# A change to a kernel

A Trainium2 kernel in raw Bass. Each change is traced through the code before it is run; then its result is given, and at the end why.

## The inputs

From the reference program:

~~~python
kernel_name = 'mk_macaron_d1_jaxref_r4_98a085'
_drawn_inputs = setup_inputs
def setup_inputs(seed: int=0):
    np.random.seed(seed)
    _w = jnp.asarray
    def _L0_attn_setup():
        import jax, jax.numpy as jnp
        import numpy as np
        B, T = (4, 512)
        D_MODEL = 256
        N_HEADS = 8
        HEAD_DIM = 64
        KV_LRANK = 64
        def _orthogonalize_per_head(w):
            chunks = w.reshape(N_HEADS, HEAD_DIM, D_MODEL)
            def ns(m):
                A = m @ m.T
                Bm = 1.5 * jnp.eye(HEAD_DIM, dtype=m.dtype) - 0.5 * A
                return Bm @ m
            return jax.vmap(ns)(chunks).reshape(w.shape)
        key = jax.random.key(seed)
        ks = jax.random.split(key, 6)
        def lin(k, out_dim, in_dim):
            bound = 1.0 / np.sqrt(in_dim)
            return jax.random.uniform(k, (out_dim, in_dim), jnp.float32, -bound, bound)
        Wq = _orthogonalize_per_head(lin(ks[0], N_HEADS * HEAD_DIM, D_MODEL))
        return {'x': jax.random.normal(ks[1], (B, T, D_MODEL), jnp.float32), 'Wq': Wq, 'Wkv_down': lin(ks[2], KV_LRANK, D_MODEL), 'Wk_up': lin(ks[3], N_HEADS * HEAD_DIM, KV_LRANK), 'Wv_up': lin(ks[4], N_HEADS * HEAD_DIM, KV_LRANK), 'Wo': lin(ks[5], D_MODEL, N_HEADS * HEAD_DIM)}
    _L0_attn_in = _L0_attn_setup()
    def _L0_ffn_setup():
        import jax, jax.numpy as jnp
        import numpy as np
        B, S, H, I, E = (2, 1024, 256, 128, 8)
        key = jax.random.key(seed)
        ks = jax.random.split(key, 5)
        scale_h = 1.0 / np.sqrt(H)
        scale_i = 1.0 / np.sqrt(I)
        return {'hidden_states': jax.random.normal(ks[0], (B, S, H), dtype=jnp.float32), 'gate_w': jax.random.normal(ks[1], (E, H), dtype=jnp.float32) * scale_h, 'w_gate': jax.random.normal(ks[2], (E, I, H), dtype=jnp.float32) * scale_h, 'w_up': jax.random.normal(ks[3], (E, I, H), dtype=jnp.float32) * scale_h, 'w_down': jax.random.normal(ks[4], (E, H, I), dtype=jnp.float32) * scale_i}
    _L0_ffn_in = _L0_ffn_setup()
    _d = {'L0_attn_x': _L0_attn_in['x'], 'L0_attn_Wq': _L0_attn_in['Wq'], 'L0_attn_Wkv_down': _L0_attn_in['Wkv_down'], 'L0_attn_Wk_up': _L0_attn_in['Wk_up'], 'L0_attn_Wv_up': _L0_attn_in['Wv_up'], 'L0_attn_Wo': _L0_attn_in['Wo'], 'L0_ffn_gate_w': _L0_ffn_in['gate_w'], 'L0_ffn_w_gate': _L0_ffn_in['w_gate'], 'L0_ffn_w_up': _L0_ffn_in['w_up'], 'L0_ffn_w_down': _L0_ffn_in['w_down']}
    _x0 = _d['L0_attn_x']
    _d['L0_attn_x'] = jax.random.normal(jax.random.fold_in(jax.random.key(seed), 1), (4, 1024, 256), dtype=_x0.dtype)
    del _x0
    return _d
def setup_inputs(seed=0):
    import zlib
    import numpy as np
    out = dict(_drawn_inputs(seed))
    spreads = {}
    factors = {'L0_attn_Wq': 3.989,
     'L0_attn_Wkv_down': 4.05,
     'L0_attn_Wk_up': 3.821,
     'L0_attn_Wv_up': 3.5,
     'L0_attn_Wo': 3.448}
    for name, (base, spread) in spreads.items():
        noise = np.random.default_rng([zlib.crc32(name.encode()), seed]).standard_normal(out[name].shape)
        drawn = base * np.exp(spread * noise) if base else spread * noise
        out[name] = jnp.asarray(drawn.astype(out[name].dtype))
    for name, factor in factors.items():
        out[name] = (out[name] * factor).astype(out[name].dtype)
    return out
~~~

## The kernel

This version passes the check below. Parts that the changes do not touch are left out, as marked.

~~~python
from contextlib import ExitStack
import concourse.bass as bass
from concourse import mybir
from concourse.alu_op_type import AluOpType as ALU
ACT = mybir.ActivationFunctionType
F32 = mybir.dt.float32
F32R = mybir.dt.float32r
I32 = mybir.dt.int32
AX_X = mybir.AxisListType.X
ds = bass.ds
P = 128
D = 256
DC = D // P
BATCH = 4
SEQ = 1024
TOK = BATCH * SEQ
NT = TOK // P
HEADS = 8
HD = 64
PAIRS = HEADS // 2
EXPERTS = 8
INNER = 128
SLOT_TILES = NT + EXPERTS
SLOTS = SLOT_TILES * P
EPS = 1e-5
SCALE = HD ** -0.5
HALF = 512
QT = SEQ // P
KT = SEQ // P
STEPS = 2 * KT
MAXES = 2 * QT * 2
LOADS = 4
RING = 4
A_STEPS = (5, 7)
def build(nc, x_in, gate_t, w_gu, w_dn, w_q, w_k, w_v, w_o_t, w_kvd, out):
    with ExitStack() as ctx:
        def sb(name, shape, dt=F32):
            return ctx.enter_context(nc.sbuf_tensor(name, shape, dt))
        sems = {}
        def sem(name):
            if name not in sems:
                sems[name] = ctx.enter_context(nc.semaphore(name))
            return sems[name]
        sorted_x = nc.dram_tensor("sorted_x", [SLOTS, D], F32, kind="Internal").ap()
        sorted_y = nc.dram_tensor("sorted_y", [SLOTS, D], F32, kind="Internal").ap()
# ... lines 46 to 48 left out
        keys = sb("keys", [P, 2, TOK], F32R)
# ... lines 50 to 53 left out
        q_shift = sb("q_shift", [P, 2, 2, SEQ], F32R)
        w_qk = sb("w_qk", [P, DC, PAIRS, P])
        w_vo = sb("w_vo", [P, PAIRS, D])
        ident = sb("ident", [P, P])
        before = sb("before", [P, P])
        ones = sb("ones", [P, P])
        gate_w = sb("gate_w", [P, DC, EXPERTS])
        kvd = sb("kvd", [P, DC, P])
# ... lines 62 to 78 left out
        def route_tmp(n):
            return arena_a[:, 6144 + n * 256:6144 + (n + 1) * 256].rearrange("p (t e) -> p t e", e=EXPERTS)
# ... lines 81 to 84 left out
        def take(n, w):
            a = take_at[0]
            take_at[0] += n * w
            return arena_b[:, a:a + n * w].rearrange("p (b n) -> p b n", b=n)
        q_raw, k_raw, v_raw, o_raw = take(PAIRS, D), take(PAIRS, HD), take(PAIRS, HD), take(PAIRS, D)
# ... lines 90 to 97 left out
        y_rows = take(RING, D)
        zeros = y_rows[:, 0, :]
        lat_f = arena_b[:, 4096:4096 + 2 * HALF].rearrange("p (b n) -> p b n", b=2)
        assert take_at[0] <= 8192
        ps = [ctx.enter_context(nc.psum_tensor(f"ps{i}", [P, 2, HALF], F32)) for i in range(3)]
        ps_o = ctx.enter_context(nc.psum_tensor("ps_o", [P, HALF], F32))
        ps_x = ctx.enter_context(nc.psum_tensor("ps_x", [P, HALF], F32))
        banks = [ps[i][:, j, :] for i in range(3) for j in range(2)] + [ps_o[:, :], ps_x[:, :]]
# ... lines 106 to 109 left out
        def x_tile(t):
            return x_res[:, ds(t * D, D)] if not isinstance(t, int) else x_res[:, t * D:(t + 1) * D]
        def each(eng, n, body):
            body(0, True)
            with eng.Fori(1, n) as i:
                body(i, False)
# ... lines 116 to 144 left out
        def act_transposed(act, tag, logits):
            def body(i, first):
                for k in range(2):
                    n = 2 * i + k
                    act.wait_ge(sem(f"row_turned_{tag}"), n + 1)
                    if logits:
                        if not first:
                            act.wait_ge(sem(f"logit_{tag}"), n - 1)
                        nc.scalar.activation(x_col[:, k, :], banks[k], ACT.Copy) \
                            .then_inc(sem(f"col_ready_{tag}"), 1)
                    else:
                        nc.scalar.activation(
                            xn_t[:, :, ds(n * 2 * P, 2 * P)].rearrange("p c (j n) -> p c j n", j=2),
                            banks[k].rearrange("p (j c n) -> p c j n", j=2, c=DC), ACT.Copy) \
                            .then_inc(sem(f"col_ready_{tag}"), 1)
            each(act, NT // 4, body)
        def dve_rows(dve, tag):
            def body(i, first):
                for k in range(2):
                    for j in range(2):
                        t = 4 * i + 2 * k + j
                        if not first and j == 0:
                            dve.wait_ge(sem(f"row_turned_{tag}"), 2 * i + k - 1)
                        nc.vector.tensor_scalar(x_row[:, k, j * D:(j + 1) * D], x_tile(t), st[:, 4, ds(t, 1)],
                                                st[:, 5, ds(t, 1)], ALU.mult, ALU.add) \
                            .then_inc(sem(f"row_ready_{tag}"), 1)
            each(dve, NT // 4, body)
# ... lines 172 to 176 left out
        def tile_stats(t, tag):
            nc.vector.bn_stats(stats[:, ds(t, 1), :], x_tile(t)).then_inc(sem(f"stats_{tag}"), 1)
        def dve_stats(dve, tag):
            if tag == "f1":
                for g in range(LOADS):
                    dve.wait_ge(sem(f"x_loaded{g}"), 16)
                    with dve.Fori(g * NT // LOADS, (g + 1) * NT // LOADS) as t:
                        tile_stats(t, tag)
            dve.wait_ge(sem(f"stats_{tag}"), NT)
            nc.vector.tensor_tensor(st[:, 0, :], stats[:, :, 1], stats[:, :, 4], ALU.add)
            link(nc.vector.tensor_tensor(st[:, 1, :], stats[:, :, 1], stats[:, :, 4], ALU.subtract))
            nc.vector.tensor_tensor(st[:, 2, :], stats[:, :, 2], stats[:, :, 5], ALU.add)
            link(nc.vector.tensor_tensor(st[:, 1, :], st[:, 1, :], st[:, 1, :], ALU.mult))
            link(nc.vector.tensor_scalar(st[:, 2, :], st[:, 2, :], 1.0 / D, EPS, ALU.mult, ALU.add))
            link(nc.vector.scalar_tensor_tensor(st[:, 2, :], st[:, 1, :], 0.25, st[:, 2, :], ALU.mult, ALU.add))
            nc.vector.tensor_copy(st[:, 1, :], st[:, 2, :]).then_inc(sem(f"var_{tag}"), 1)
            dve.wait_ge(sem(f"std_{tag}"), 1)
            link(nc.vector.reciprocal(st[:, 4, :], st[:, 3, :]))
            link(nc.vector.tensor_tensor(st[:, 1, :], st[:, 4, :], st[:, 4, :], ALU.mult))
            link(nc.vector.tensor_tensor(st[:, 1, :], st[:, 1, :], st[:, 2, :], ALU.mult))
            link(nc.vector.tensor_scalar(st[:, 1, :], st[:, 1, :], -0.5, 1.5, ALU.mult, ALU.add))
            link(nc.vector.tensor_tensor(st[:, 4, :], st[:, 4, :], st[:, 1, :], ALU.mult))
            link(nc.vector.scalar_tensor_tensor(st[:, 5, :], st[:, 0, :], -0.5, st[:, 4, :], ALU.mult, ALU.mult))
        def act_std(act, tag):
            act.wait_ge(sem(f"var_{tag}"), 1)
            nc.scalar.activation(st[:, 3, :], st[:, 1, :], ACT.Sqrt).then_inc(sem(f"std_{tag}"), 1)
        def dve_route(dve, tag):
# ... lines 204 to 260 left out
            dve.wait_ge(sem(f"tile_expert_{tag}"), 1)
        def pool_row0(pool, tag):
            row0 = arena_a[:, 6144 + 1400:6144 + 1400 + SLOT_TILES]
            pool.iota(row0, [[P, SLOT_TILES]], base=0, channel_multiplier=0,
                      allow_small_or_imprecise_dtypes=True).then_inc(sem(f"row0_{tag}"), 1)
        def pe_ranks(pe, tag):
            pe.wait_ge(sem(f"one_hot_{tag}"), 1)
            hot = route_tmp(0).rearrange("p t e -> p (t e)")
            nc.tensor.matmul(banks[3][:, 0:NT * EXPERTS], before[:, :], hot, start=True, stop=True) \
                .then_inc(sem(f"ranks_{tag}"), 1)
            nc.tensor.matmul(banks[4][:, 0:NT * EXPERTS], ones[:, :], hot, start=True, stop=True) \
                .then_inc(sem(f"ranks_{tag}"), 1)
        def act_exp_top(act, tag):
            act.wait_ge(sem(f"top_{tag}"), 1)
            nc.scalar.activation(st[:, 3, :], st[:, 7, :], ACT.Exp, scale=-1.0).then_inc(sem(f"exp_top_{tag}"), 1)
        def dve_scatter(dve, tag):
            def body(i, first):
                for k in range(RING):
                    t = RING * i + k
                    if not first:
                        dve.wait_ge(sem(f"scattered{k}_{tag}"), 16 * i)
                    nc.vector.tensor_copy(slot_now[:, k:k + 1], slots[:, ds(t, 1)]) \
                        .then_inc(sem(f"to_scatter_{tag}"), 1)
                    nc.vector.tensor_scalar(rows_out[:, k, :], x_tile(t), st[:, 4, ds(t, 1)], st[:, 5, ds(t, 1)],
                                            ALU.mult, ALU.add).then_inc(sem(f"to_scatter_{tag}"), 1)
            each(dve, NT // RING, body)
        def pool_scatter(pool, tag):
            pool.wait_ge(sem("zero_filled"), 16)
            for t in range(NT):
                k = t % RING
                pool.wait_ge(sem(f"to_scatter_{tag}"), 2 * (t + 1))
                pool.indirect_dma_start(sorted_x[:, :], bass.IndirectOffsetOnAxis(ap=slot_now[:, k:k + 1], axis=0),
                                        rows_out[:, k, :], None).then_inc(sem(f"scattered{k}_{tag}"), 16)
        def sp_experts(sp, tag):
            groups = SLOT_TILES // RING
            for k in range(RING):
                sp.wait_ge(sem(f"scattered{k}_{tag}"), 16 * (NT // RING))
            def load(i, first):
                for k in range(RING):
                    t = RING * i + k
                    row = t * P if first else sp.snap(t * P)
                    if not first:
                        sp.wait_ge(sem(f"in_turned_{tag}"), t - RING + 1)
                    sp.dma_start(rows_in[:, k, :], sorted_x[ds(row, P), :]).then_inc(sem(f"in{k}_{tag}"), 16)
            def store(i):
                for k in range(RING):
                    t = RING * i + k
                    row = t * P if isinstance(t, int) else sp.snap(t * P)
                    sp.wait_ge(sem(f"y_ready_{tag}"), t + 1)
                    sp.dma_start(sorted_y[ds(row, P), :], y_rows[:, k, :]).then_inc(sem(f"y_stored{k}_{tag}"), 16)
            load(0, True)
            with sp.Fori(1, groups) as i:
                load(i, False)
                store(i - 1)
            store(groups - 1)
        def old(t, n):
            return not isinstance(t, int) or t >= n
        def in_range(t):
            return not isinstance(t, int) or 0 <= t < SLOT_TILES
        def expert_tiles(eng, tile):
            groups = SLOT_TILES // RING
            for t in range(2 * RING):
                tile(t, t % RING)
            with eng.Fori(2, groups - 1) as i:
                for k in range(RING):
                    tile(RING * i + k, k)
            for t in range(SLOT_TILES - RING, SLOT_TILES + 2):
                tile(t, t % RING)
        def pe_experts(pe, tag):
            def turn(t, k):
                pe.wait_ge(sem(f"in{k}_{tag}"), 16 * (t // RING + 1) if isinstance(t, int) else (t - k) * 4 + 16)
                if old(t, 2):
                    pe.wait_ge(sem(f"in_copied_{tag}"), t - 1)
                for c in range(DC):
                    last = nc.tensor.transpose(banks[k % 2][:, c * P:(c + 1) * P], rows_in[:, k, c * P:(c + 1) * P],
                                               ident[:, :])
                last.then_inc(sem(f"in_turned_{tag}"), 1)
            def expert(t):
                return pe.value_load(tile_expert[0:1, ds(t, 1)], min_val=0, max_val=EXPERTS - 1)
            def gate_up(t, k):
                e = expert(t)
                pe.wait_ge(sem(f"in_copied_{tag}"), t + 1)
                if old(t, 2):
                    pe.wait_ge(sem(f"hid_{tag}"), t - 1)
                for c in range(DC):
                    last = nc.tensor.matmul(banks[2 + k % 2][:, 0:2 * INNER], rows_t[:, k % 2, c * P:(c + 1) * P],
                                            arena_a[:, ds(e * (DC * 2 * INNER) + c * 2 * INNER, 2 * INNER)],
                                            start=(c == 0), stop=(c == DC - 1))
                last.then_inc(sem(f"gate_up_{tag}"), 1)
            def turn_hidden(t, k):
                pe.wait_ge(sem(f"hid_{tag}"), t + 1)
                if old(t, 2):
                    pe.wait_ge(sem(f"hid_copied_{tag}"), t - 1)
                nc.tensor.transpose(banks[4 + k % 2][:, 0:P], hid[:, k % 2, :], ident[:, :]) \
                    .then_inc(sem(f"hid_turned_{tag}"), 1)
            def down(t, k):
                e = expert(t)
                pe.wait_ge(sem(f"hid_copied_{tag}"), t + 1)
                if old(t, 2):
                    pe.wait_ge(sem(f"y_ready_{tag}"), t - 1)
                nc.tensor.matmul(banks[6 + k % 2][:, 0:D], hid_t[:, k % 2, :], arena_a[:, ds(e * D + 4096, D)],
                                 start=True, stop=True).then_inc(sem(f"down_{tag}"), 1)
            def tile(t, k):
                if in_range(t):
                    gate_up(t, k)
                if in_range(t - 2):
                    down(t - 2, (k - 2) % RING)
                if in_range(t + 2):
                    turn(t + 2, (k + 2) % RING)
                if in_range(t - 1):
                    turn_hidden(t - 1, (k - 1) % RING)
            pe.wait_ge(sem(f"experts_loaded_{tag}"), 32)
            pe.wait_ge(sem(f"tile_expert_{tag}"), 1)
            turn(0, 0)
            turn(1, 1)
            expert_tiles(pe, tile)
        def act_experts(act, tag):
            def copy_in(t, k):
                act.wait_ge(sem(f"in_turned_{tag}"), t + 1)
                if old(t, 2):
                    act.wait_ge(sem(f"gate_up_{tag}"), t - 1)
                nc.scalar.activation(rows_t[:, k % 2, :], banks[k % 2][:, 0:D], ACT.Copy) \
                    .then_inc(sem(f"in_copied_{tag}"), 1)
            def silu(t, k):
                act.wait_ge(sem(f"gate_up_{tag}"), t + 1)
                if old(t, 2):
                    act.wait_ge(sem(f"hid_{tag}"), t - 1)
                nc.scalar.activation(silu_g[:, k % 2, :], banks[2 + k % 2][:, 0:INNER], ACT.Silu) \
                    .then_inc(sem(f"silu_{tag}"), 1)
            def tile(t, k):
                if in_range(t):
                    silu(t, k)
                if in_range(t + 2):
                    copy_in(t + 2, (k + 2) % RING)
            copy_in(0, 0)
            copy_in(1, 1)
            expert_tiles(act, tile)
        def dve_experts(dve, tag):
            def copy_hidden(t, k):
                dve.wait_ge(sem(f"hid_turned_{tag}"), t + 1)
                if old(t, 2):
                    dve.wait_ge(sem(f"down_{tag}"), t - 1)
                nc.vector.tensor_copy(hid_t[:, k % 2, :], banks[4 + k % 2][:, 0:P]) \
                    .then_inc(sem(f"hid_copied_{tag}"), 1)
            def gated(t, k):
                dve.wait_ge(sem(f"silu_{tag}"), t + 1)
                if old(t, 2):
                    dve.wait_ge(sem(f"hid_turned_{tag}"), t - 1)
                nc.vector.tensor_tensor(hid[:, k % 2, :], silu_g[:, k % 2, :], banks[2 + k % 2][:, INNER:2 * INNER],
                                        ALU.mult).then_inc(sem(f"hid_{tag}"), 1)
            def y_out(t, k):
                dve.wait_ge(sem(f"down_{tag}"), t + 1)
                if old(t, RING):
                    dve.wait_ge(sem(f"y_stored{k}_{tag}"), 16 * (t // RING) if isinstance(t, int) else (t - k) * 4)
                nc.vector.tensor_copy(y_rows[:, k, :], banks[6 + k % 2][:, 0:D]).then_inc(sem(f"y_ready_{tag}"), 1)
            def tile(t, k):
                if in_range(t - 2):
                    copy_hidden(t - 2, (k - 2) % RING)
                if in_range(t):
                    gated(t, k)
                if in_range(t - 2):
                    y_out(t - 2, (k - 2) % RING)
            expert_tiles(dve, tile)
        def pool_gather(pool, tag):
            for k in range(RING):
                pool.wait_ge(sem(f"y_stored{k}_{tag}"), 16 * (SLOT_TILES // RING))
            for t in range(NT):
                k = t % RING
                pool.wait_ge(sem(f"slot_back_{tag}"), t + 1)
                pool.indirect_dma_start(rows_out[:, k, :], None, sorted_y[:, :],
                                        bass.IndirectOffsetOnAxis(ap=slot_now[:, k:k + 1], axis=0)) \
                    .then_inc(sem(f"gathered{k}_{tag}"), 16)
# ... lines 433 to 458 left out
        def act_queries(act, slot, c, n):
            act.wait_ge(sem("q_made"), n + 1)
            for a in range(2):
                nc.scalar.activation(q_split[0:HD, slot, a, c * HALF:(c + 1) * HALF], ps_x[a * HD:(a + 1) * HD, :],
                                     ACT.Copy).then_inc(sem("q_hi"), 1)
        def dve_queries(dve, slot, c, n):
            for a in range(2):
# ... lines 466 to 476 left out
        def dve_max(dve, m, n):
            dve.wait_ge(sem("max_scores"), n + 1)
            nc.vector.tensor_reduce(maxes[:, m:m + 1], ps_m[m % 2], AX_X, ALU.max).then_inc(sem("max_taken"), 1)
        def dve_shift(dve, n, u):
            dve.wait_ge(sem("max_taken"), n)
            pairs = maxes[:, :].rearrange("p (q h) -> p q h", h=2)
            hi = shift_q[:, :].rearrange("p (a s q) -> p a s q", a=2, s=2)
            nc.vector.tensor_tensor(top_q[:, :], pairs[:, :, 0], pairs[:, :, 1], ALU.max) \
                .then_inc(sem("shift_top"), 1)
            dve.wait_ge(sem("shift_top"), u + 1)
            top = top_q[:, :].rearrange("p (a q) -> p a q", a=2)
            if not isinstance(u, int) or u > 0:
                dve.wait_ge(sem("shift_turned"), u)
            nc.vector.tensor_scalar(hi[:, :, 0, :].bitcast(F32R), top, -1.0, None, ALU.mult) \
                .then_inc(sem("shift_hi"), 1)
            dve.wait_ge(sem("shift_hi"), u + 1)
            nc.vector.scalar_tensor_tensor(hi[:, :, 1, :].bitcast(F32R), top, -1.0, hi[:, :, 0, :],
                                           ALU.mult, ALU.subtract).then_inc(sem("shift_lo"), 1)
        def pe_shift(pe, u):
            pe.wait_ge(sem("shift_lo"), u + 1)
            nc.tensor.transpose(ps_x[0:4 * QT, 0:P], shift_q[:, :], ident[:, :]).then_inc(sem("shift_turned"), 1)
        def act_shift(act, u, b=None, p=None):
            act.wait_ge(sem("shift_turned"), u + 1)
            if b is not None:
                act.wait_ge(sem(f"shift_placed{p % 2}"), 32 * (2 * b + p // 2 + 1))
            nc.scalar.activation(shift_t[:, :], ps_x[0:4 * QT, 0:P], ACT.Copy).then_inc(sem("shift_copied"), 1)
        def sp_shift(sp, slot, u):
            sp.wait_ge(sem("shift_copied"), u + 1)
            for a in range(2):
                sp.dma_start(q_shift[HD:HD + 2, slot % 2, a, :].bitcast(F32),
                             shift_t[2 * QT * a:2 * QT * (a + 1), :].bitcast(F32)).then_inc(sem(f"shift_placed{slot % 2}"), 16)
        def sp_queries(sp, slot):
            sp.dma_start(q_shift[0:HD, slot % 2, :, :].bitcast(F32), q_split[0:HD, slot, :, :].bitcast(F32)).then_inc(sem(f"q_copied{slot % 2}"), 16)
        def pe_latents(pe):
            def make(j):
# ... lines 512 to 529 left out
        def act_latents(act):
            for j in range(TOK // HALF):
                act.wait_ge(sem("lat_made"), j + 1)
                if j >= 2:
                    act.wait_ge(sem("lat_turned"), j - 1)
                nc.scalar.activation(lat_f[:, j % 2, :], banks[2 + j % 2], ACT.Copy).then_inc(sem("lat_f"), 1)
                nc.scalar.activation(keys[:, 0, j * HALF:(j + 1) * HALF], banks[2 + j % 2], ACT.Copy) \
                    .then_inc(sem("lat_hi"), 1)
        def dve_latents(dve):
            for j in range(TOK // HALF):
                cols = slice(j * HALF, (j + 1) * HALF)
                dve.wait_ge(sem("lat_hi"), j + 1)
                nc.vector.tensor_tensor(keys[0:HD, 1, cols], banks[2 + j % 2][0:HD, :],
                                        keys[0:HD, 0, cols].bitcast(F32), ALU.subtract).then_inc(sem("lat_lo"), 1)
                dve.wait_ge(sem("lat_turned"), j + 1)
                nc.vector.tensor_copy(latent[:, 4 * j:4 * j + 4, :],
                                      banks[4 + j % 2].rearrange("p (g n) -> p g n", g=4)[:, :, 0:HD]) \
                    .then_inc(sem("lat_rows"), 1)
        def max_at(s):
            return min(5 * s // 2, MAXES)
        STEP_B = PAIRS * STEPS
        SUM_B = PAIRS * 2 * (KT - 1)
        def pe_attention(pe):
# ... lines 553 to 562 left out
            pe.wait_ge(sem("batch_ready"), 48)
            pe.wait_ge(sem("keys_fill"), 1)
            pe.wait_ge(sem("q_fill"), 1)
            with pe.Fori(0, BATCH) as b:
                bn = (b + 1) % BATCH
# ... lines 568 to 584 left out
                def values(p, s):
                    c, kt = s // KT, s % KT
                    n = p * STEPS + s
                    pe.wait_ge(sem("exp_done"), STEP_B * b + n + 1)
                    if kt == 0 and p + c:
                        pe.wait_ge(sem("o_copied"), 2 * PAIRS * b + 2 * p + c)
                    for a in range(2):
                        src = prob_sum[:, c, a, :] if kt == 0 else prob[:, kt % 2, a, :]
                        last = nc.tensor.matmul(ps_o[a * HD:(a + 1) * HD, :], latent_now[:, kt, :], src,
                                                start=(kt == 0), stop=(kt == KT - 1))
                    last.then_inc(sem("valued"), 1)
                def turn_sum(p, c, a):
                    if a == 0:
                        pe.wait_ge(sem("summed"), SUM_B * b + (2 * p + c + 1) * (KT - 1))
                    if p + c + a:
                        pe.wait_ge(sem("denom"), 4 * PAIRS * b + 4 * p + 2 * c + a)
                    for g in range(4):
                        last = nc.tensor.transpose(ps_x[:, g * P:(g + 1) * P],
                                                   prob_sum[:, c, a, g * P:(g + 1) * P], ident[:, :])
                    last.then_inc(sem("sum_turned"), 1)
                def spread(p, c):
                    pe.wait_ge(sem("inv_denom"), 2 * PAIRS * b + 2 * p + c + 1)
                    for g in range(4):
                        for a in range(2):
                            last = nc.tensor.matmul(ps_x[a * HD:(a + 1) * HD, g * P:(g + 1) * P],
                                                    inv_denom[:, a, g:g + 1].to_broadcast([P, HD]), ident[:, :],
                                                    start=True, stop=True)
                    last.then_inc(sem("spread"), 1)
                for p in range(PAIRS):
                    wrap_m, wrap_a = p == PAIRS - 1, p >= PAIRS - 2
                    for s in range(STEPS):
                        todo = list(range(max_at(s), max_at(s + 1)))
                        def piece():
                            if todo:
                                m = todo.pop(0)
                                if m == 0:
                                    pe.wait_ge(sem("q_lo"), 4 * PAIRS * b + 4 * (p + 1) + 4)
                                pe_max(pe, (p + 1) % PAIRS, m, (bn if wrap_m else b) * SEQ,
                                       MAXES * PAIRS * b + MAXES * (p + 1) + m, False)
                        scores(p, s, 0)
# ... lines 625 to 630 left out
                        if p and s in (2, 3):
                            turn_sum(p - 1, 1, s - 2)
                        if p and s == 4:
                            spread(p - 1, 1)
                        if s in A_STEPS:
                            c = A_STEPS.index(s)
                            n = 2 * PAIRS * b + 2 * (p + 2) + c
                            pe.wait_ge(sem("q_lo"), 2 * n)
                            if p:
                                pe.wait_ge(sem("normed"), 2 * PAIRS * b + 2 * p)
                            pe_queries(pe, (p + 2) % PAIRS, c, (bn if wrap_a else b) * SEQ + c * HALF, n)
                        if s in (10, 11):
                            if s == 10:
                                pe.wait_ge(sem("q_lo"), 4 * PAIRS * b + 4 * (p + 3))
                            turn_sum(p, 0, s - 10)
                        if s == 12:
                            spread(p, 0)
                        if s == 14:
                            pe.wait_ge(sem("normed"), 2 * PAIRS * b + 2 * p + 1)
                            pe_shift(pe, PAIRS * b + p + 1)
                values(PAIRS - 1, STEPS - 1)
                pe.wait_ge(sem("shift_copied"), PAIRS * b + PAIRS + 1)
                turn_sum(PAIRS - 1, 1, 0)
                turn_sum(PAIRS - 1, 1, 1)
                spread(PAIRS - 1, 1)
                pe.wait_ge(sem("normed"), 2 * PAIRS * b + 2 * PAIRS)
                for t in range(QT):
                    if t >= 2:
                        pe.wait_ge(sem("att_added"), QT * b + t - 1)
                    else:
                        pe.wait_ge(sem("max_taken"), MAXES * PAIRS * b + MAXES * (PAIRS + 1))
                    for p in range(PAIRS):
                        last = nc.tensor.matmul(ps_m[t % 2][:, 0:D], att_o[:, p, t * P:(t + 1) * P], w_vo[:, p, :],
                                                start=(p == 0), stop=(p == PAIRS - 1))
                    last.then_inc(sem("projected"), 1)
                pe.wait_ge(sem("att_added"), QT * b + QT)
        def act_attention(act):
            for n in range(4):
                act_queries(act, n // 2, n % 2, n)
            act_shift(act, 0)
            with act.Fori(0, BATCH) as b:
                def exps(p, s):
                    c, kt = s // KT, s % KT
                    n = p * STEPS + s
                    act.wait_ge(sem("scored"), STEP_B * b + n + 1)
                    k = 2 * p + c
                    if kt == 0:
                        if p:
                            act.wait_ge(sem("sum_turned"), 4 * PAIRS * b + 4 * (p - 1) + 2 * c + 2)
                    else:
                        g = k * (KT - 1) + kt - 1
                        used_sum = g - (1 if kt == 1 else 3 if kt == 2 else 2)
                        used_val = n - (2 if kt >= 3 else 2 if kt == 1 else 4)
                        if used_sum >= 0:
                            act.wait_ge(sem("summed"), SUM_B * b + used_sum + 1)
                            act.wait_ge(sem("valued"), STEP_B * b + used_val + 1)
                    dst = prob_sum[:, c, :, :] if kt == 0 else prob[:, kt % 2, :, :]
                    nc.scalar.activation(dst, ps_s[n % 2][:, :, :], ACT.Exp, scale=SCALE).then_inc(sem("exp_done"), 1)
                def copy_o(p, c):
                    act.wait_ge(sem("valued"), STEP_B * b + p * STEPS + (c + 1) * KT)
                    nc.scalar.activation(att_o[:, p, c * HALF:(c + 1) * HALF], ps_o[:, :], ACT.Copy) \
                        .then_inc(sem("o_copied"), 1)
                for p in range(PAIRS):
                    for s in range(STEPS):
                        exps(p, s)
                        if s == 0 and p:
                            copy_o(p - 1, 1)
                        if s == KT:
                            copy_o(p, 0)
                        if s in A_STEPS:
                            c = A_STEPS.index(s)
                            act_queries(act, (p + 2) % PAIRS, c, 2 * PAIRS * b + 2 * (p + 2) + c)
                        if s == 14:
                            act_shift(act, PAIRS * b + p + 1, b, p)
                copy_o(PAIRS - 1, 1)
        def dve_attention(dve):
            for n in range(4):
                dve_queries(dve, n // 2, n % 2, n)
            for m in range(MAXES):
                dve_max(dve, m, m)
            dve_shift(dve, MAXES, 0)
            with dve.Fori(0, BATCH) as b:
                def denoms(p, c, a):
                    n = 4 * PAIRS * b + 4 * p + 2 * c + a
                    dve.wait_ge(sem("sum_turned"), n + 1)
                    if a == 0 and p + c:
                        dve.wait_ge(sem("inv_denom"), 2 * PAIRS * b + 2 * p + c)
                    nc.vector.tensor_reduce(denom[:, a, :], ps_x[:, :].rearrange("p (g n) -> p g n", g=4), AX_X,
                                            ALU.add).then_inc(sem("denom"), 1)
                    if a == 1:
                        dve.wait_ge(sem("denom"), n + 1)
                        if p + c:
                            dve.wait_ge(sem("spread"), 2 * PAIRS * b + 2 * p + c)
                        nc.vector.reciprocal(inv_denom[:, :, :], denom[:, :, :]).then_inc(sem("inv_denom"), 1)
                def norm(p, c):
                    dve.wait_ge(sem("spread"), 2 * PAIRS * b + 2 * p + c + 1)
                    dve.wait_ge(sem("o_copied"), 2 * PAIRS * b + 2 * p + c + 1)
                    o = att_o[:, p, c * HALF:(c + 1) * HALF]
                    nc.vector.tensor_tensor(o, o, ps_x[:, :], ALU.mult).then_inc(sem("normed"), 1)
                for p in range(PAIRS):
                    for s in range(STEPS):
                        for m in range(max_at(s), max_at(s + 1)):
                            dve_max(dve, m, MAXES * PAIRS * b + MAXES * (p + 1) + m)
                        if p and s in (2, 3):
                            denoms(p - 1, 1, s - 2)
                        if p and s == 4:
                            norm(p - 1, 1)
                        if s in A_STEPS:
                            c = A_STEPS.index(s)
                            dve_queries(dve, (p + 2) % PAIRS, c, 2 * PAIRS * b + 2 * (p + 2) + c)
                        if s in (10, 11):
                            denoms(p, 0, s - 10)
                        if s == 12:
                            norm(p, 0)
                        if s == 13:
                            dve_shift(dve, MAXES * PAIRS * b + MAXES * (p + 2), PAIRS * b + p + 1)
                denoms(PAIRS - 1, 1, 0)
                denoms(PAIRS - 1, 1, 1)
                norm(PAIRS - 1, 1)
                for t in range(QT):
                    dve.wait_ge(sem("projected"), QT * b + t + 1)
                    x = x_res[:, ds((b * QT + t) * D, D)]
                    nc.vector.tensor_tensor(x, x, ps_m[t % 2][:, 0:D], ALU.add).then_inc(sem("att_added"), 1)
                    dve.wait_ge(sem("att_added"), QT * b + t + 1)
                    tile_stats(b * QT + t, "f2")
            dve.wait_ge(sem("att_added"), NT)
        def pool_attention(pool):
            with pool.Fori(0, BATCH) as b:
                for p in range(PAIRS):
                    for c in range(2):
                        for kt in range(1, KT):
                            n = p * STEPS + c * KT + kt
                            k = 2 * p + c
                            pool.wait_ge(sem("exp_done"), STEP_B * b + n + 1)
                            if kt == 1:
                                pool.wait_ge(sem("valued"), STEP_B * b + n)
                            else:
                                pool.wait_ge(sem("summed"), SUM_B * b + k * (KT - 1) + kt - 1)
                            t = prob_sum[:, c, :, :].rearrange("p a n -> p (a n)")
                            nc.gpsimd.tensor_tensor(t, t, prob[:, kt % 2, :, :].rearrange("p a n -> p (a n)"), ALU.add) \
                                .then_inc(sem("summed"), 1)
        def sp_attention(sp):
            def batch(b, ready):
                key0, tile0 = (0, 0) if isinstance(b, int) else (sp.snap(b * SEQ), sp.snap(b * KT))
                ready()
                sp.dma_start(keys_now[:, 0, :].bitcast(F32), keys[:, 0, ds(key0, SEQ)].bitcast(F32)).then_inc(sem("batch_ready"), 16)
                sp.dma_start(keys_now[:, 1, :].bitcast(F32), keys[:, 1, ds(key0, SEQ)].bitcast(F32)).then_inc(sem("batch_ready"), 16)
                sp.dma_start(latent_now[:, :, :], latent[:, ds(tile0, KT), :]).then_inc(sem("batch_ready"), 16)
            sp.wait_ge(sem("lat_rows"), TOK // HALF)
            sp.wait_ge(sem("lat_lo"), TOK // HALF)
            sp.wait_ge(sem("keys_fill"), 1)
            batch(0, lambda: None)
            sp.wait_ge(sem("q_hi"), 8)
            sp.wait_ge(sem("q_fill"), 1)
            sp_queries(sp, 0)
            sp_shift(sp, 0, 0)
            with sp.Fori(0, BATCH) as b:
                for p in range(PAIRS):
                    if p:
# ... lines 790 to 792 left out
                def used_up():
                    sp.wait_ge(sem("valued"), STEP_B * b + STEP_B)
                batch((b + 1) % BATCH, used_up)
            sp.wait_ge(sem("batch_ready"), 48 * (BATCH + 1))
            for k in range(2):
                n = BATCH * PAIRS // 2 + 1 - k
                sp.wait_ge(sem(f"q_copied{k}"), 16 * n)
                sp.wait_ge(sem(f"shift_placed{k}"), 32 * n)
        @block.sync
        def _(sp):
            for g in range(LOADS):
                n = NT // LOADS
                sp.dma_start(x_res[:, g * n * D:(g + 1) * n * D].rearrange("p (t d) -> p t d", d=D),
                             x_tiles[:, g * n:(g + 1) * n, :]).then_inc(sem(f"x_loaded{g}"), 16)
            sp.dma_start(gate_w[:, :, :], gate_t).then_inc(sem("consts_loaded"), 16)
            for half in range(2):
                sp.dma_start(kvd[:, :, half * HD:(half + 1) * HD], w_kvd).then_inc(sem("consts_loaded"), 16)
            for dst, src in ((q_raw, w_q), (k_raw, w_k), (v_raw, w_v), (o_raw, w_o_t)):
                sp.dma_start(dst, src).then_inc(sem("raw_loaded"), 16)
            sp.wait_ge(sem("zeroed"), 1)
            sp.dma_start(sorted_x.rearrange("(n p) d -> p n d", p=P),
                         zeros.unsqueeze(1).to_broadcast([P, SLOT_TILES, D])).then_inc(sem("zero_filled"), 16)
            sp.dma_start(gu_sb, w_gu).then_inc(sem("experts_loaded_f1"), 16)
            sp.dma_start(dn_sb, w_dn).then_inc(sem("experts_loaded_f1"), 16)
            sp_experts(sp, "f1")
            sp_attention(sp)
            sp.wait_ge(sem("att_added"), NT)
            sp.dma_start(gu_sb, w_gu).then_inc(sem("experts_loaded_f2"), 16)
            sp.dma_start(dn_sb, w_dn).then_inc(sem("experts_loaded_f2"), 16)
            sp_experts(sp, "f2")
            with sp.Fori(0, NT) as t:
                col = sp.snap(t * D)
                sp.wait_ge(sem("ffn_added_f2"), t + 1)
                sp.dma_start(out_tiles[:, ds(t, 1), :], x_res[:, ds(col, D)].unsqueeze(1)) \
                    .then_inc(sem("out_stored"), 16)
            sp.wait_ge(sem("out_stored"), 16 * NT)
        @block.gpsimd
        def _(pool):
            def mask(dst, compare, name, fill, base):
                pool.affine_select(out=base, in_=base, pattern=[[-1, P]], compare_op=compare, fill=fill,
                                   base=0, channel_multiplier=1).then_inc(sem(name), 1)
            pool.memset(ones[:, :], 1.0).then_inc(sem("filled"), 1)
            pool.memset(ident[:, :], 0.0).then_inc(sem("filled"), 1)
            pool.memset(before[:, :], 0.0).then_inc(sem("filled"), 1)
            pool.wait_ge(sem("filled"), 3)
            mask(ident, ALU.not_equal, "masks", 1.0, ident[:, :])
            mask(before, ALU.is_ge, "masks", 1.0, before[:, :])
            pool.iota(small[:, 7, :], [[-1, EXPERTS]], base=EXPERTS, channel_multiplier=0,
                      allow_small_or_imprecise_dtypes=True).then_inc(sem("masks"), 1)
            pool_row0(pool, "f1")
            pool_scatter(pool, "f1")
            pool_gather(pool, "f1")
            pool_attention(pool)
            pool.wait_ge(sem("att_added"), NT)
            pool_row0(pool, "f2")
            pool_scatter(pool, "f2")
            pool_gather(pool, "f2")
        @block.vector
        def _(dve):
            nc.vector.memset(zeros, 0.0).then_inc(sem("zeroed"), 1)
            nc.vector.memset(keys[HD:P, 1, :].bitcast(F32), 0.0).then_inc(sem("dve_fill"), 1)
            nc.vector.memset(q_shift[HD:P, :, :, :].bitcast(F32), 0.0).then_inc(sem("q_fill"), 1)
            dve.wait_ge(sem("dve_fill"), 1)
            nc.vector.memset(keys[HD:HD + 2, 1, :].bitcast(F32), 1.0).then_inc(sem("keys_fill"), 1)
            for p in range(PAIRS):
                for a in range(2):
                    dve.wait_ge(sem("folded"), 4 * p + 2 * a + 1)
                    nc.vector.tensor_copy(w_qk[:, :, p, a * HD:(a + 1) * HD],
                                          banks[a].rearrange("p (c n) -> p c n", c=DC)[:, :, 0:HD]) \
                        .then_inc(sem("fold_copied"), 1)
                    dve.wait_ge(sem("folded"), 4 * p + 2 * a + 2)
                    nc.vector.tensor_copy(w_vo[a * HD:(a + 1) * HD, p, :], banks[2 + a][a * HD:(a + 1) * HD, 0:D]) \
                        .then_inc(sem("fold_copied"), 1)
            for tag in ("f1", "f2"):
                dve_stats(dve, tag)
                if tag == "f1":
                    dve.wait_ge(sem("masks"), 3)
                dve_rows(dve, tag)
                dve_route(dve, tag)
                dve_scatter(dve, tag)
                dve_experts(dve, tag)
                dve_gather(dve, tag)
                if tag == "f1":
                    dve_stats(dve, "att")
                    dve_rows(dve, "att")
                    dve_latents(dve)
                    dve_attention(dve)
        @block.scalar
        def _(act):
            act_std(act, "f1")
            act_transposed(act, "f1", True)
            act_exp_top(act, "f1")
            act_experts(act, "f1")
            act_std(act, "att")
            act_transposed(act, "att", False)
            act_latents(act)
            act_attention(act)
            act_std(act, "f2")
            act_transposed(act, "f2", True)
            act_exp_top(act, "f2")
            act_experts(act, "f2")
        @block.tensor
        def _(pe):
            pe.wait_ge(sem("raw_loaded"), 64)
            for p in range(PAIRS):
                for a in range(2):
                    h = slice(a * HD, (a + 1) * HD)
                    if p:
                        pe.wait_ge(sem("fold_copied"), 4 * (p - 1) + 2 * a + 2)
                    for c in range(DC):
                        last = nc.tensor.matmul(banks[a][:, 256 * c:256 * c + HD], q_raw[h, p, c * P:(c + 1) * P],
                                                k_raw[h, p, :], start=True, stop=True)
                    last.then_inc(sem("folded"), 1)
                    nc.tensor.matmul(banks[2 + a][h, 0:D], v_raw[h, p, :], o_raw[h, p, :],
                                     start=True, stop=True).then_inc(sem("folded"), 1)
            pe.wait_ge(sem("consts_loaded"), 48)
            pe.wait_ge(sem("masks"), 3)
            pe.wait_ge(sem("fold_copied"), 4 * PAIRS)
            pe_transposed(pe, "f1", True)
            pe_ranks(pe, "f1")
            pe_experts(pe, "f1")
            pe_transposed(pe, "att", False)
            pe_latents(pe)
            pe_attention(pe)
            pe_transposed(pe, "f2", True)
            pe_ranks(pe, "f2")
            pe_experts(pe, "f2")
_OUT = ((BATCH, SEQ, D), "float32")
def kernel(L0_attn_x, L0_attn_Wq, L0_attn_Wkv_down, L0_attn_Wk_up, L0_attn_Wv_up, L0_attn_Wo,
# ... lines 922 to 925 left out
    def rows(w):
        w = np.asarray(w)
        return w.reshape(-1, P, w.shape[-1]).transpose(1, 0, 2)
# ... lines 929 to 942 left out
    args = [nc.dram_tensor(name, a.shape, F32, kind="ExternalInput").ap() for name, a in arrays.items()]
    out = nc.dram_tensor("out", _OUT[0], F32, kind="ExternalOutput").ap()
# ... lines 945 to 948 left out
~~~

## The check

Each version is built for the chip and then run in the instruction-level simulator with its race detector on. The run must end, and the outputs must be finite and agree with the reference within bounds. A version can fail by a data race, a semaphore race, a deadlock, NaN or inf, wrong values, a read of memory that it has not written, or a refusal by the build. The simulator fills memory that was never written with NaN and refuses most reads of bytes that still belong to an earlier tile.

## Change 1, to the kernel above

~~~diff
--- before.py
+++ after.py
@@ -292,7 +292,6 @@
                 pool.indirect_dma_start(sorted_x[:, :], bass.IndirectOffsetOnAxis(ap=slot_now[:, k:k + 1], axis=0),
                                         rows_out[:, k, :], None).then_inc(sem(f"scattered{k}_{tag}"), 16)
         def sp_experts(sp, tag):
-            groups = SLOT_TILES // RING
             for k in range(RING):
                 sp.wait_ge(sem(f"scattered{k}_{tag}"), 16 * (NT // RING))
             def load(i, first):
@@ -302,17 +301,9 @@
                     if not first:
                         sp.wait_ge(sem(f"in_turned_{tag}"), t - RING + 1)
                     sp.dma_start(rows_in[:, k, :], sorted_x[ds(row, P), :]).then_inc(sem(f"in{k}_{tag}"), 16)
-            def store(i):
-                for k in range(RING):
-                    t = RING * i + k
-                    row = t * P if isinstance(t, int) else sp.snap(t * P)
-                    sp.wait_ge(sem(f"y_ready_{tag}"), t + 1)
-                    sp.dma_start(sorted_y[ds(row, P), :], y_rows[:, k, :]).then_inc(sem(f"y_stored{k}_{tag}"), 16)
             load(0, True)
-            with sp.Fori(1, groups) as i:
+            with sp.Fori(1, SLOT_TILES // RING) as i:
                 load(i, False)
-                store(i - 1)
-            store(groups - 1)
         def old(t, n):
             return not isinstance(t, int) or t >= n
         def in_range(t):
@@ -324,7 +315,7 @@
             with eng.Fori(2, groups - 1) as i:
                 for k in range(RING):
                     tile(RING * i + k, k)
-            for t in range(SLOT_TILES - RING, SLOT_TILES + 2):
+            for t in range(SLOT_TILES - RING, SLOT_TILES + 3):
                 tile(t, t % RING)
         def pe_experts(pe, tag):
             def turn(t, k):
@@ -387,11 +378,17 @@
                     act.wait_ge(sem(f"hid_{tag}"), t - 1)
                 nc.scalar.activation(silu_g[:, k % 2, :], banks[2 + k % 2][:, 0:INNER], ACT.Silu) \
                     .then_inc(sem(f"silu_{tag}"), 1)
+            def store(t, k):
+                row = t * P if isinstance(t, int) else act.snap(t * P)
+                act.wait_ge(sem(f"y_ready_{tag}"), t + 1)
+                act.dma_start(sorted_y[ds(row, P), :], y_rows[:, k, :]).then_inc(sem(f"y_stored{k}_{tag}"), 16)
             def tile(t, k):
                 if in_range(t):
                     silu(t, k)
                 if in_range(t + 2):
                     copy_in(t + 2, (k + 2) % RING)
+                if in_range(t - 3):
+                    store(t - 3, (k - 3) % RING)
             copy_in(0, 0)
             copy_in(1, 1)
             expert_tiles(act, tile)
@@ -649,12 +646,7 @@
                             pe.wait_ge(sem("normed"), 2 * PAIRS * b + 2 * p + 1)
                             pe_shift(pe, PAIRS * b + p + 1)
                 values(PAIRS - 1, STEPS - 1)
-                pe.wait_ge(sem("shift_copied"), PAIRS * b + PAIRS + 1)
-                turn_sum(PAIRS - 1, 1, 0)
-                turn_sum(PAIRS - 1, 1, 1)
-                spread(PAIRS - 1, 1)
-                pe.wait_ge(sem("normed"), 2 * PAIRS * b + 2 * PAIRS)
-                for t in range(QT):
+                def project(t):
                     if t >= 2:
                         pe.wait_ge(sem("att_added"), QT * b + t - 1)
                     else:
@@ -663,6 +655,15 @@
                         last = nc.tensor.matmul(ps_m[t % 2][:, 0:D], att_o[:, p, t * P:(t + 1) * P], w_vo[:, p, :],
                                                 start=(p == 0), stop=(p == PAIRS - 1))
                     last.then_inc(sem("projected"), 1)
+                for t in range(QT // 2):
+                    project(t)
+                pe.wait_ge(sem("shift_copied"), PAIRS * b + PAIRS + 1)
+                turn_sum(PAIRS - 1, 1, 0)
+                turn_sum(PAIRS - 1, 1, 1)
+                spread(PAIRS - 1, 1)
+                pe.wait_ge(sem("normed"), 2 * PAIRS * b + 2 * PAIRS)
+                for t in range(QT // 2, QT):
+                    project(t)
                 pe.wait_ge(sem("att_added"), QT * b + QT)
         def act_attention(act):
             for n in range(4):
@@ -744,15 +745,19 @@
                             norm(p, 0)
                         if s == 13:
                             dve_shift(dve, MAXES * PAIRS * b + MAXES * (p + 2), PAIRS * b + p + 1)
-                denoms(PAIRS - 1, 1, 0)
-                denoms(PAIRS - 1, 1, 1)
-                norm(PAIRS - 1, 1)
-                for t in range(QT):
+                def add_projected(t):
                     dve.wait_ge(sem("projected"), QT * b + t + 1)
                     x = x_res[:, ds((b * QT + t) * D, D)]
                     nc.vector.tensor_tensor(x, x, ps_m[t % 2][:, 0:D], ALU.add).then_inc(sem("att_added"), 1)
                     dve.wait_ge(sem("att_added"), QT * b + t + 1)
                     tile_stats(b * QT + t, "f2")
+                for t in range(QT // 2):
+                    add_projected(t)
+                denoms(PAIRS - 1, 1, 0)
+                denoms(PAIRS - 1, 1, 1)
+                norm(PAIRS - 1, 1)
+                for t in range(QT // 2, QT):
+                    add_projected(t)
             dve.wait_ge(sem("att_added"), NT)
         def pool_attention(pool):
             with pool.Fori(0, BATCH) as b:
@@ -804,11 +809,6 @@
                 n = NT // LOADS
                 sp.dma_start(x_res[:, g * n * D:(g + 1) * n * D].rearrange("p (t d) -> p t d", d=D),
                              x_tiles[:, g * n:(g + 1) * n, :]).then_inc(sem(f"x_loaded{g}"), 16)
-            sp.dma_start(gate_w[:, :, :], gate_t).then_inc(sem("consts_loaded"), 16)
-            for half in range(2):
-                sp.dma_start(kvd[:, :, half * HD:(half + 1) * HD], w_kvd).then_inc(sem("consts_loaded"), 16)
-            for dst, src in ((q_raw, w_q), (k_raw, w_k), (v_raw, w_v), (o_raw, w_o_t)):
-                sp.dma_start(dst, src).then_inc(sem("raw_loaded"), 16)
             sp.wait_ge(sem("zeroed"), 1)
             sp.dma_start(sorted_x.rearrange("(n p) d -> p n d", p=P),
                          zeros.unsqueeze(1).to_broadcast([P, SLOT_TILES, D])).then_inc(sem("zero_filled"), 16)
@@ -831,6 +831,7 @@
             def mask(dst, compare, name, fill, base):
                 pool.affine_select(out=base, in_=base, pattern=[[-1, P]], compare_op=compare, fill=fill,
                                    base=0, channel_multiplier=1).then_inc(sem(name), 1)
+            pool.memset(zeros, 0.0).then_inc(sem("zeroed"), 1)
             pool.memset(ones[:, :], 1.0).then_inc(sem("filled"), 1)
             pool.memset(ident[:, :], 0.0).then_inc(sem("filled"), 1)
             pool.memset(before[:, :], 0.0).then_inc(sem("filled"), 1)
@@ -849,20 +850,6 @@
             pool_gather(pool, "f2")
         @block.vector
         def _(dve):
-            nc.vector.memset(zeros, 0.0).then_inc(sem("zeroed"), 1)
-            nc.vector.memset(keys[HD:P, 1, :].bitcast(F32), 0.0).then_inc(sem("dve_fill"), 1)
-            nc.vector.memset(q_shift[HD:P, :, :, :].bitcast(F32), 0.0).then_inc(sem("q_fill"), 1)
-            dve.wait_ge(sem("dve_fill"), 1)
-            nc.vector.memset(keys[HD:HD + 2, 1, :].bitcast(F32), 1.0).then_inc(sem("keys_fill"), 1)
-            for p in range(PAIRS):
-                for a in range(2):
-                    dve.wait_ge(sem("folded"), 4 * p + 2 * a + 1)
-                    nc.vector.tensor_copy(w_qk[:, :, p, a * HD:(a + 1) * HD],
-                                          banks[a].rearrange("p (c n) -> p c n", c=DC)[:, :, 0:HD]) \
-                        .then_inc(sem("fold_copied"), 1)
-                    dve.wait_ge(sem("folded"), 4 * p + 2 * a + 2)
-                    nc.vector.tensor_copy(w_vo[a * HD:(a + 1) * HD, p, :], banks[2 + a][a * HD:(a + 1) * HD, 0:D]) \
-                        .then_inc(sem("fold_copied"), 1)
             for tag in ("f1", "f2"):
                 dve_stats(dve, tag)
                 if tag == "f1":
@@ -870,6 +857,11 @@
                 dve_rows(dve, tag)
                 dve_route(dve, tag)
                 dve_scatter(dve, tag)
+                if tag == "f1":
+                    nc.vector.memset(keys[HD:P, 1, :].bitcast(F32), 0.0).then_inc(sem("keys_zero"), 1)
+                    nc.vector.memset(q_shift[HD:P, :, :, :].bitcast(F32), 0.0).then_inc(sem("q_fill"), 1)
+                    dve.wait_ge(sem("keys_zero"), 1)
+                    nc.vector.memset(keys[HD:HD + 2, 1, :].bitcast(F32), 1.0).then_inc(sem("keys_fill"), 1)
                 dve_experts(dve, tag)
                 dve_gather(dve, tag)
                 if tag == "f1":
@@ -879,6 +871,21 @@
                     dve_attention(dve)
         @block.scalar
         def _(act):
+            for dst, src in ((q_raw, w_q), (k_raw, w_k), (v_raw, w_v), (o_raw, w_o_t)):
+                act.dma_start(dst, src).then_inc(sem("raw_loaded"), 16)
+            act.dma_start(gate_w[:, :, :], gate_t).then_inc(sem("consts_loaded"), 16)
+            for half in range(2):
+                act.dma_start(kvd[:, :, half * HD:(half + 1) * HD], w_kvd).then_inc(sem("consts_loaded"), 16)
+            for p in range(PAIRS):
+                for a in range(2):
+                    act.wait_ge(sem("folded"), 4 * p + 2 * a + 1)
+                    nc.scalar.activation(w_qk[:, :, p, a * HD:(a + 1) * HD],
+                                         banks[a].rearrange("p (c n) -> p c n", c=DC)[:, :, 0:HD], ACT.Copy) \
+                        .then_inc(sem("fold_copied"), 1)
+                    act.wait_ge(sem("folded"), 4 * p + 2 * a + 2)
+                    nc.scalar.activation(w_vo[a * HD:(a + 1) * HD, p, :], banks[2 + a][a * HD:(a + 1) * HD, 0:D],
+                                         ACT.Copy) \
+                        .then_inc(sem("fold_copied"), 1)
             act_std(act, "f1")
             act_transposed(act, "f1", True)
             act_exp_top(act, "f1")
~~~

### Trace

1. Hunks in diff order.
 - `sp_experts`: SP keeps the loads of `rows_in` (`in{k}`, `in_turned`) and loses `store` (`y_ready`, `y_stored{k}`).
 - `expert_tiles`: the tail range ends at `SLOT_TILES + 3`.
 - `act_experts`: `store(t - 3)` from the ACT queue, `y_rows` to `sorted_y`.
 - `pe_attention`: `project(0..3)` moves ahead of the last `turn_sum`/`spread`; `project(4..7)` stays after them. It touches `ps_m`, `att_o`, `projected`.
 - `dve_attention`: `add_projected(0..3)` moves ahead of the last `denoms`/`norm`. It touches `x_res`, `att_added`.
 - SP block: constant and raw weight DMAs leave.
 - Pool block: `memset(zeros)` with `zeroed`.
 - DVE block: fills move after `dve_scatter` of f1, `dve_fill` becomes `keys_zero`, and the fold copies leave.
 - ACT block: raw and constant DMAs, then fold copies from `banks[0..3]` into `w_qk` and `w_vo`.

2. SP loads. `SLOT_TILES` is 40, so groups 1..9 load t = 4..39. Load t waits for `in_turned` at `t - RING + 1`: t=4 waits 1, t=39 waits 36, so the `turn` of t-4 has read the slot. That turn itself waited on `in{k}`, so the increments of two loads never mix on one `in{k}`. `groups` is gone from `sp_experts`, and its only uses there are gone too. `expert_tiles` has its own `groups`.

3. Tail range. Tiles now run 36..42. At t=42 on PE, `in_range` of 42, 40, 44 and 41 is false, so nothing is issued. On DVE, 40 and 42 are false. On ACT, `in_range(39)` is true with k = (2-3)%4 = 3 = 39%4. Stores: t=3..7 give 0..4; the Fori, i=2..8, gives t=8..35 and stores 5..32; the tail gives 33..39. That is 40 stores, ten per slot. `pool_gather` waits 16*10 per slot, which agrees.

4. Does the register form address the right slot? For i=2, k=0: t-3 = 5 and (0-3)%4 = 1, slot 1. `act.snap(t * P)` gives row 640, inside 5120. For i=8, k=3: 32, slot 0, row 4096. The wait is `y_ready` at t+1, attached to the DVE copy into that slot. The slot and rows are right.

5. Can ACT block the pipeline? At ACT tile t, `silu(t)` and `copy_in(t+2)` precede the store, which needs `y_out(t-3)`, in DVE tile t-1. That needs `silu` count t and `down(t-3)`, in PE tile t-1. PE tile t-1 needs `in_copied` up to t, given by `copy_in(t-1)` in ACT tile t-3; its `turn(t+1)` comes after `down`. In the other direction, `y_out(t)` waits for the store of t-4, issued in ACT tile t-1. For t=4 this is store 0 in ACT tile 3, while `y_out(4)` stands in DVE tile 6. Every edge points to an earlier tile, so there is no cycle. The tail t=42 needs `y_ready` 40 from DVE tile 41, and nothing in that tile waits on store 39.

6. Can two increments of one `y_stored{k}` mix? Store t waits `y_ready` t+1, and that copy waited for `y_stored{k}` at 16*(t//4). So the previous store on that semaphore has landed in full. In flight there is one per slot.

7. Later users of `y_rows`. `lat_f` and other parts of `arena_b` are written by ACT, and a DMA on its queue is not ordered with its later activations. The order must come from waits: `y_stored` full, Pool gather, DVE gather, then `var_att`, which ACT waits on. The body of `dve_gather` is left out, but `pool_gather` visibly starts only after all stores. The f2 stores to `sorted_y` follow `y_ready_f2` from DVE, later than the f1 gather in that same chain. Moving the issuer removes no edge here.

8. `project(0..3)`. These read `att_o[:, p, t*P:(t+1)*P]` for t≤3, columns 0..511, the c=0 half. Are all four pairs normalised? `normed` runs (0,0)=1, (0,1)=2, ..., (2,1)=6, (3,0)=7. At p=3, s=14 PE runs `pe.wait_ge(sem("normed"), 2 * PAIRS * b + 2 * p + 1)`, which is 8b+7. So every c=0 half is ready and ordered before `project(0)`. ACT's `copy_o(3,1)` may run beside it and writes columns 512..1023, which are disjoint. The columns of t=4..7 are read only after `normed` 8b+8.

9. PSUM under the projections. For t<2 PE waits `max_taken` 128b+160: 32 initial plus 4*32 per batch gives 160 at b=0, and `max_at(16)` is 32, so DVE supplies them all inside its p loop. Project 2 waits `att_added` 8b+1, project 3 8b+2, project 4 8b+3, project 7 8b+6, each the add that read the same `ps_m[t % 2]`. The definition of `ps_m` is left out. `ps_x` and `ps_o` are separate names, and ACT and DVE use them by those names.

10. Is there a cycle between PE and DVE? DVE now adds 0..3 first. PE: `values(3,15)`, projects 0..3 paced by the adds, then `shift_copied` 4b+5, then `turn_sum(3,1,0)` with `denom` 16b+14, given by `denoms(3,0,1)`. DVE finishes add 3 on `projected` 8b+4, then `denoms(3,1,0)` raises `denom` to 16b+15, letting `turn_sum` a=1 go. `spread` and `norm` bring `normed` to 8b+8. DVE then waits `projected` 8b+5 while PE issues project 4, whose `att_added` 8b+3 is already met. For b=3 the counts are 24+8 = 32 = `NT`. The same order holds on both engines. `ps_x` still changes hands only after `shift_copied`.

11. Crossing the batch. Next-batch `exps(0,0)` has no `sum_turned` wait at p=0; it relies on `scored`. PE scores come after the loop edge, after both `turn_sum(3,1,*)` and the `att_added` 8b+8 wait. `prob_sum` is therefore safe. `x_res` and `stats` are written by DVE alone, and `tile_stats` waits for its own `att_added`.

12. Folding on ACT. The DMAs are issued first and block nothing; PE waits `raw_loaded` 64 = 4*16 and `consts_loaded` 48 = 3*16, both full totals. For p=0, a=0 PE writes banks 0 and 2 (`folded` 1, 2); for a=1, banks 1 and 3 (3, 4). For p=1, a=0 it waits `fold_copied` 2, when ACT has read banks 0 and 2; a=1 waits 4, banks 1 and 3. The last pair waits 14 and 16 of the counts through p=2, i.e. 4*2+2=10 and 12; corrected: for p=3 the waits are 10 and 12, matching the copies of p=2. PE then waits 16 before `pe_transposed`. The activation reads fp32 PSUM and writes fp32 SBUF, legal for ScalarE.

13. DVE no longer waits for `folded`. Could `x_row` or another `arena_b` take overlap `q_raw`? The takes are partly left out. `dve_rows` writes `x_row` only after `dve.wait_ge(sem(f"std_{tag}"), 1)`, and `act_std` on ACT stands after all the fold waits, up to `folded` 16. So even an overlap would be ordered. Before that point DVE writes only `stats` and `st`, whose declarations are left out.

14. `zeros`. Pool writes SBUF fp32, legal. SP waits `zeroed` 1 before reading it, and `zeroed` has one increment. `y_out(0)` overwrites the slot after `zero_filled`, scatter, load and PE, a full chain.

15. Moved fills. `keys[HD:P, 1]` is cleared, `keys_zero` waited, then two rows set to 1.0 with `keys_fill`. SP waits `keys_fill` before `batch(0)` and `q_fill` before any write of `q_shift`; PE waits both. `dve_latents` writes partitions 0..63 of plane 1 and `act_latents` plane 0, both disjoint. No printed line still waits on `dve_fill`. The DVE reaches the fills without needing them.

16. Weighing. No printed count, slot or ordering fails. The riskiest new access is the early read of `att_o` by `project(0..3)`, closed by the s=14 wait on `normed` at 8b+7. Next is the early DVE start, closed by `std_f1`. The remaining risk lies in left-out buffer views. The forecast is that the version passes.

Verdict before the run: it passes the check (chance of passing: 88 in 100).

### Result

The version passed the check.

## Why change 1 passed

A near version failed with a data race:

~~~text
RaceCondition: Serialization hazard (Pool instruction with Q7 core 4 writing SBUF partitions 64-79 then Pool instruction with Q7 core 0 writing SBUF partitions 64-79): the earlier instruction is Pool instruction #13 and engine Pool is only synchronized with Pool instructions through #7 when the current instruction issues; two Q7 cores both reading, or both writing, the same 16 SBUF partitions at the same time can corrupt data and hang the Pool engine (seen on trn2 hardware). Make the Pool engine wait for the earlier instruction's completion before it issues the current one.
Earlier instruction:
[cut]
~~~

From that version to this one:

~~~diff
--- before.py
+++ after.py
@@ -832,4 +832,5 @@
                 pool.affine_select(out=base, in_=base, pattern=[[-1, P]], compare_op=compare, fill=fill,
                                    base=0, channel_multiplier=1).then_inc(sem(name), 1)
+            pool.memset(zeros, 0.0).then_inc(sem("zeroed"), 1)
             pool.memset(ones[:, :], 1.0).then_inc(sem("filled"), 1)
             pool.memset(ident[:, :], 0.0).then_inc(sem("filled"), 1)
@@ -840,10 +841,5 @@
             pool.iota(small[:, 7, :], [[-1, EXPERTS]], base=EXPERTS, channel_multiplier=0,
                       allow_small_or_imprecise_dtypes=True).then_inc(sem("masks"), 1)
-            pool.memset(zeros, 0.0).then_inc(sem("zeroed"), 1)
             pool_row0(pool, "f1")
-            pool.memset(keys[HD:P, 1, :].bitcast(F32), 0.0).then_inc(sem("keys_zero"), 1)
-            pool.memset(q_shift[HD:P, :, :, :].bitcast(F32), 0.0).then_inc(sem("q_fill"), 1)
-            pool.wait_ge(sem("keys_zero"), 1)
-            pool.memset(keys[HD:HD + 2, 1, :].bitcast(F32), 1.0).then_inc(sem("keys_fill"), 1)
             pool_scatter(pool, "f1")
             pool_gather(pool, "f1")
@@ -862,4 +858,9 @@
                 dve_route(dve, tag)
                 dve_scatter(dve, tag)
+                if tag == "f1":
+                    nc.vector.memset(keys[HD:P, 1, :].bitcast(F32), 0.0).then_inc(sem("keys_zero"), 1)
+                    nc.vector.memset(q_shift[HD:P, :, :, :].bitcast(F32), 0.0).then_inc(sem("q_fill"), 1)
+                    dve.wait_ge(sem("keys_zero"), 1)
+                    nc.vector.memset(keys[HD:HD + 2, 1, :].bitcast(F32), 1.0).then_inc(sem("keys_fill"), 1)
                 dve_experts(dve, tag)
                 dve_gather(dve, tag)
~~~

The place most easily broken is which engine runs the fills `keys[HD:P, 1, :]` and `q_shift[HD:P, :, :, :]`. The near version ran them on Pool, directly after `pool_row0(pool, "f1")`. By the message, Q7 cores are counted from an operand's start partition. A full-height instruction puts core 4 on partitions 64-79, while an operand starting at `HD` = 64 puts core 0 there. The last wait before the fills was `pool.wait_ge(sem("filled"), 3)`, which agrees with "synchronized with Pool instructions through #7". The message, as cut here, prints no source lines. The later instruction is likely the first `keys` fill and #13 likely the `pool_row0` iota, or possibly the `zeros` memset before it. The wait on `keys_zero` came after the first two fills, so it could not help the first.

This version issues the fills as `nc.vector.memset(...)`, which uses no Q7 core. `dve.wait_ge(sem("keys_zero"), 1)` orders the overlapping write of 1.0, and `keys_fill` and `q_fill` release the readers. In the Pool block the printed operands, `zeros` included, start at partition 0, so each core keeps its own partitions. The deciding rule comes from the message. The Trainium skill adds that consecutive Pool instructions are no barrier between cores.

On a chip. No chip run of this version is shown, and a pass in the simulator leaves that open.

The trace in hindsight. The forecast was right. Steps 5, 8, 9, 10 and 12 carried it, yet no step tested the Q7 map. Step 14 closes Pool's new memset with "Pool writes SBUF fp32, legal", and step 15 checks the moved fills only for order and overlap.

Step 5, "Every edge points to an earlier tile", is false: `silu(t)` waits for `gate_up` t+1, raised in PE tile t, and `down(t-2)` waits for `copy_hidden(t-2)` in DVE tile t. Still no cycle follows. Step 11, "written by DVE alone", is false for `x_res`: SP's opening loads write it too, ordered by `x_loaded`. Step 12 corrects its own 14 and 16 to 10 and 12.

Steps 7, 9, 11 and 13 lean on left-out lines; the simulator pass settles those doubts for the simulator only.

To carry over. When a change moves a memset onto or off Pool, compare the start partitions of neighbouring Pool compute instructions: a full-height operand starting at 0 and an operand starting at 64 put different Q7 cores on the same 16 partitions, and if both read or both write them, Pool needs a wait or an explicit drain that covers the earlier one's completion.
